# Edge-placement pass of the GNN sort stage: scratch buffers of the repetition count and the Vector engine's waits on its own semaphores

A Trainium2 kernel in raw Bass, reviewed for correctness before it was run.

## The reference

~~~python
import numpy as np
import jax
import jax.numpy as jnp
def _softmax(x, axis=-1):
    return jax.nn.softmax(x, axis=axis)
def _gelu(x):
    return jax.nn.gelu(x, approximate=True)
def _silu(x):
    return jax.nn.silu(x)
def _sigmoid(x):
    return jax.nn.sigmoid(x)
def _layernorm(x, axis=-1, eps=1e-05):
    m = jnp.mean(x, axis=axis, keepdims=True)
    v = jnp.var(x, axis=axis, keepdims=True)
    return (x - m) / jnp.sqrt(v + eps)
def _scatter_add(tgt, idx, src, axis=0):
    return tgt.at[idx].add(src)
def _segment_sum(src, seg, n):
    return jax.ops.segment_sum(src, seg, n)
kernel_name = 'mk_gnn_preln_d2_gnn_r8_a7d9f8'
def setup_inputs(seed: int=0):
    np.random.seed(seed)
    _w = jnp.asarray
    def _rec_inputs():
        import jax
        import jax.numpy as jnp
        _gk = jax.random.key(seed)
        x = -0.0005121 + 1.001 * jax.random.normal(jax.random.fold_in(_gk, 1), (12500, 32), jnp.float32)
        src = jax.random.randint(jax.random.fold_in(_gk, 2), (400000,), 0, 12500, jnp.int32)
        dst = jnp.minimum((12500 * jax.random.uniform(jax.random.fold_in(_gk, 3), (400000,)) ** 2.0).astype(jnp.int32), 99999)
        _o = jnp.argsort(dst, stable=True)
        src = src[_o]
        dst = dst[_o]
        edge_attr_16 = -3.57403e-05 + 0.999761 * jax.random.normal(jax.random.fold_in(_gk, 11), (400000, 16), jnp.float32)
        edge_weight = jax.random.uniform(jax.random.fold_in(_gk, 14), (400000,), jnp.float32, 0.0, 0.999999)
        return (x, src, dst, edge_attr_16, edge_weight)
    x, src, dst, edge_attr_16, edge_weight = _rec_inputs()
    def _L0_gnn_setup():
        import jax, jax.numpy as jnp
        import numpy as np
        N_ATOMS = 12500
        N_EDGES = 37500
        ATOM_DIM = 32
        BOND_DIM = 16
        STEPS = 4
        def _gru_cell(x, h, W_ih, W_hh, b_ih, b_hh):
            gi = x @ W_ih.T + b_ih
            gh = h @ W_hh.T + b_hh
            i_r, i_z, i_n = jnp.split(gi, 3, axis=-1)
            h_r, h_z, h_n = jnp.split(gh, 3, axis=-1)
            r = jax.nn.sigmoid(i_r + h_r)
            z = jax.nn.sigmoid(i_z + h_z)
            n = jnp.tanh(i_n + r * h_n)
            return (1.0 - z) * n + z * h
        key = jax.random.key(seed)
        ks = jax.random.split(key, 8)
        atom_features = jax.random.normal(ks[0], (N_ATOMS, ATOM_DIM), dtype=jnp.float32)
        bond_features = jax.random.normal(ks[1], (N_EDGES, BOND_DIM), dtype=jnp.float32)
        pair_indices = jax.random.randint(ks[2], (N_EDGES, 2), 0, N_ATOMS, dtype=jnp.int64 if jax.config.jax_enable_x64 else jnp.int32)
        W_bond = jax.random.normal(ks[3], (BOND_DIM, ATOM_DIM * ATOM_DIM), dtype=jnp.float32) * 0.05
        b_bond = jnp.zeros((ATOM_DIM * ATOM_DIM,), dtype=jnp.float32)
        W_ih = jax.random.normal(ks[4], (3 * ATOM_DIM, ATOM_DIM), dtype=jnp.float32) * 0.1
        W_hh = jax.random.normal(ks[5], (3 * ATOM_DIM, ATOM_DIM), dtype=jnp.float32) * 0.1
        b_ih = jnp.zeros((3 * ATOM_DIM,), dtype=jnp.float32)
        b_hh = jnp.zeros((3 * ATOM_DIM,), dtype=jnp.float32)
        return {'atom_features': atom_features, 'bond_features': bond_features, 'pair_indices': pair_indices, 'W_bond': W_bond, 'b_bond': b_bond, 'W_ih': W_ih, 'W_hh': W_hh, 'b_ih': b_ih, 'b_hh': b_hh}
    _L0_gnn_all = _L0_gnn_setup()
    _L0_gnn_in = {k: v for k, v in _L0_gnn_all.items() if k in ('W_bond', 'b_bond', 'W_ih', 'W_hh', 'b_ih', 'b_hh')}
    del _L0_gnn_all
    def _L1_gnn_setup():
        import jax, jax.numpy as jnp
        import numpy as np
        N_NODES = 12500
        N_EDGES = 200000
        D_FEAT = 32
        key = jax.random.key(seed)
        k1, k2, k3 = jax.random.split(key, 3)
        x = jax.random.normal(k1, (N_NODES, D_FEAT), dtype=jnp.float32)
        edge_index = jax.random.randint(k2, (2, N_EDGES), 0, N_NODES, dtype=jnp.int64)
        edge_weight = jax.random.uniform(k3, (N_EDGES,), dtype=jnp.float32)
        return {'x': x, 'edge_index': edge_index, 'edge_weight': edge_weight}
    _L1_gnn_all = _L1_gnn_setup()
    _L1_gnn_in = {k: v for k, v in _L1_gnn_all.items() if k in ()}
    del _L1_gnn_all
    return {'x': x, 'src': src, 'dst': dst, 'edge_attr_16': edge_attr_16, 'edge_weight': edge_weight, 'L0_gnn_W_bond': _L0_gnn_in['W_bond'], 'L0_gnn_b_bond': _L0_gnn_in['b_bond'], 'L0_gnn_W_ih': _L0_gnn_in['W_ih'], 'L0_gnn_W_hh': _L0_gnn_in['W_hh'], 'L0_gnn_b_ih': _L0_gnn_in['b_ih'], 'L0_gnn_b_hh': _L0_gnn_in['b_hh']}
def reference(x, src, dst, edge_attr_16, edge_weight, L0_gnn_W_bond, L0_gnn_b_bond, L0_gnn_W_ih, L0_gnn_W_hh, L0_gnn_b_ih, L0_gnn_b_hh):
    import jax
    import jax.numpy as jnp
    def _L0_gnn_ref(atom_features, bond_features, pair_indices, W_bond, b_bond, W_ih, W_hh, b_ih, b_hh):
        import jax, jax.numpy as jnp
        import numpy as np
        N_ATOMS = 12500
        N_EDGES = 37500
        ATOM_DIM = 32
        BOND_DIM = 16
        STEPS = 4
        def _gru_cell(x, h, W_ih, W_hh, b_ih, b_hh):
            gi = x @ W_ih.T + b_ih
            gh = h @ W_hh.T + b_hh
            i_r, i_z, i_n = jnp.split(gi, 3, axis=-1)
            h_r, h_z, h_n = jnp.split(gh, 3, axis=-1)
            r = jax.nn.sigmoid(i_r + h_r)
            z = jax.nn.sigmoid(i_z + h_z)
            n = jnp.tanh(i_n + r * h_n)
            return (1.0 - z) * n + z * h
        n_atoms, d = atom_features.shape
        edge_mats = (bond_features @ W_bond + b_bond).reshape(-1, d, d)
        dst = pair_indices[:, 0]
        nbr = pair_indices[:, 1]
        h = atom_features
        for _ in range(STEPS):
            msg = jnp.einsum('eij,ej->ei', edge_mats, h[nbr])
            agg = jax.ops.segment_sum(msg, dst, num_segments=n_atoms)
            h = _gru_cell(agg, h, W_ih, W_hh, b_ih, b_hh)
        return h
    def _L1_gnn_ref(x, edge_index, edge_weight):
        import jax, jax.numpy as jnp
        import numpy as np
        N_NODES = 12500
        N_EDGES = 200000
        D_FEAT = 32
        num_nodes = x.shape[0]
        row, col = (edge_index[0], edge_index[1])
        deg = jax.ops.segment_sum(jnp.ones_like(edge_weight), col, num_segments=num_nodes)
        deg_inv_sqrt = jnp.where(deg > 0, jax.lax.rsqrt(deg), 0.0)
        norm = deg_inv_sqrt[row] * edge_weight * deg_inv_sqrt[col]
        msgs = x[row] * norm[:, None]
        out = jax.ops.segment_sum(msgs, col, num_segments=num_nodes)
        return out
    edge_index = jnp.stack([src, dst])
    edge_index_t = jnp.stack([src, dst], axis=1)
    h = jnp.maximum(_layernorm(x, axis=-1), 0.0)
    x = x + _L0_gnn_ref(h, edge_attr_16, edge_index_t, L0_gnn_W_bond, L0_gnn_b_bond, L0_gnn_W_ih, L0_gnn_W_hh, L0_gnn_b_ih, L0_gnn_b_hh)
    h = jnp.maximum(_layernorm(x, axis=-1), 0.0)
    x = x + _L1_gnn_ref(h, edge_index, edge_weight)
    return x
_drawn_inputs = setup_inputs
def setup_inputs(seed=0):
    import zlib
    import numpy as np
    out = dict(_drawn_inputs(seed))
    spreads = {'L0_gnn_b_bond': (0.0, 0.1), 'L0_gnn_b_ih': (0.0, 0.1), 'L0_gnn_b_hh': (0.0, 0.1)}
    factors = {}
    for name, (base, spread) in spreads.items():
        noise = np.random.default_rng([zlib.crc32(name.encode()), seed]).standard_normal(out[name].shape)
        drawn = base * np.exp(spread * noise) if base else spread * noise
        out[name] = jnp.asarray(drawn.astype(out[name].dtype))
    for name, factor in factors.items():
        out[name] = (out[name] * factor).astype(out[name].dtype)
    return out
~~~

## The kernel before

This version failed with a data race:

~~~text
RaceCondition: Single-core race (core 0)
WRITE(junk) without proper synchronization with prior op WRITE(junk) which is DVE instruction #843, but this WRITE is only synchronized with DVE instructions through #839.
Prior Instruction I-1668 : DVE TensorScalarPtr wait:S[keys_copied]>=4 out=[dt.bfloat16@junk_set:[[384, 128], [1, 128]], dt.float32@repetitions0_set:[[25, 128], [1, 1]]] in=[dt.float32@key_row0_set:[[3200, 128], [25, 128]], dt.float32@key3_f0_set:[[25, 128], [1, 1]], dt.float32@constants_psum_set+384:[[512, 128], [1, 128]]] op0=AluOpType.is_equal reverse0=False op1=AluOpType.mult reverse1=False apply_transpose=False is_tensor_scalar_addr=False is_scalar_tensor_tensor=True is_tensor_tensor_scan=False negate_second_output=False 
Current Instruction I-1669 : DVE TensorScalarPtr out=[dt.bfloat16@junk_set:[[384, 128], [1, 256]], dt.float32@repetitions0_set+1:[[25, 128], [1, 1]]] in=[dt.float32@key_row0_set:[[3200, 128], [1, 2], [25, 128]], dt.float32@key3_f0_set+1:[[25, 128], [1, 1]], dt.float32@constants_psum_set+256:[[512, 128], [1, 256]]] op0=AluOpType.is_equal reverse0=False op1=AluOpType.mult reverse1=False apply_transpose=False is_tensor_scalar_addr=False is_scalar_tensor_tensor=True is_tensor_tensor_scan=False negate_second_output=False 
~~~

Parts that the change does not touch are left out, as marked.

~~~python
from contextlib import ExitStack
import concourse.bass as bass
from concourse import mybir
F32 = mybir.dt.float32
BF16 = mybir.dt.bfloat16
I32 = mybir.dt.int32
ALU = mybir.AluOpType
ACT = mybir.ActivationFunctionType
AX = mybir.AxisListType
P = 128
STEPS = 4
CH = 4
NQ = 4
QP = P // NQ
CPT = QP // CH
J1 = 25
JG = 5
J2 = 16
J3 = P // CPT
GI = 4
GB = 7
BIG = 1 << 23
EPS = 1e-5
# ... lines 24 to 48 left out
def gnn_program(nc, x, src, dst, attr, weight, w_bond, b_bond, w_ih, w_hh, b_ih, b_hh, out):
    N, D = x.shape
    E = src.shape[0]
    KA = attr.shape[1]
    assert D == 32 and KA == 16 and E % (P * J1) == 0
    HB = up(N, P) // P
    HG = up(HB, GB)
    NG = HG // GB
# ... lines 57 to 62 left out
    QS = T3 * QP
    QC = QS // CH
    NCH = NQ * QC
    FULL = N // P
    REST = N - FULL * P
    NT = J3 * CPT
    NGR = IT3 // GI
    GW = GI * NT
    assert T3 * P < BIG and T2 * P < BIG and HB <= P and HB * D <= 7 * 512 and NT == P and T2 % 4 == 0
    r3 = nc.dram_tensor("edges_by_node", [T3 * P, W3], F32).ap()
    m2 = nc.dram_tensor("messages_by_bucket", [T2 * P, D + 1], F32).ap()
    st = nc.dram_tensor("chunk_sums", [NCH, D], F32).ap()
    ht = nc.dram_tensor("h_table", [HG * P, D], F32).ap()
    gx = nc.dram_tensor("g_by_chunk", [NCH, D], F32).ap()
    gs = nc.dram_tensor("g_of_every_chunk", [NCH, D], F32).ap()
    flags = nc.dram_tensor("carry_flags", [NCH, 1], F32).ap()
    keys_d = nc.dram_tensor("source_keys", [E], F32).ap()
    lo_d_s = nc.dram_tensor("source_low_keys", [E], BF16).ap()
    outer = ExitStack()
    with outer:
        def sem(name):
            return outer.enter_context(nc.semaphore(name))
        def alloc(stack):
            def sb(name, shape, dt=F32):
                return stack.enter_context(nc.sbuf_tensor(name, shape, dt))
            def pb(name, shape, dt=F32):
                return stack.enter_context(nc.psum_tensor(name, shape, dt))
# ... lines 90 to 122 left out
        with ExitStack() as sort:
# ... lines 124 to 304 left out
                    ch(dve.tensor_scalar(ni[:], ni[:], 7, None, ALU.logical_shift_right))
                    ch(dve.tensor_copy(t1[:], ni[:]))
                    ch(dve.tensor_tensor_scan(starts[:], one, t1[:], 0.0, ALU.mult, ALU.add))
                    ch(dve.tensor_tensor(starts[:], starts[:], t1[:], ALU.subtract))
                    product("transpose", ps[0:HB, 0:P], starts[:])
                    ch(dve.tensor_copy(tb[0:HB, :], ps[0:HB, 0:1]))
                    ch(dve.tensor_scalar(starts[:], starts[:], float(P), None, ALU.mult))
                    dve.wait_ge(s_io2, 1)
                    ch(dve.tensor_copy(tile_f[:], tile_i[:]))
                    ch(dve.tensor_scalar(at_or_after[0:HB], tile_f[0:HB], tb[0:HB, 0:1], None, ALU.is_ge))
                    for a, m in spans_of:
                        product(ps[:, 0:m], ones_f[0:HB, :], at_or_after[0:HB, a:a + m])
                        ch(dve.tensor_scalar(hi_t[:, a:a + m], ps[:, 0:m], -1.0, None, ALU.add))
                    ch(dve.tensor_copy(tile_i[0:1, :], hi_t[0:1, :]))
                    four = tile_i[0:1, :].rearrange("p (w k) -> p w k", k=4)
                    for j in (1, 2, 3):
                        ch(dve.tensor_scalar(four[:, :, j], four[:, :, j], 7 * j, None, ALU.logical_shift_left))
                        ch(dve.tensor_tensor(four[:, :, 0], four[:, :, 0], four[:, :, j], ALU.bitwise_or))
                    ch(dve.tensor_copy(pack_d[:].bitcast(F32), four[:, :, 0].bitcast(F32)))
                    nd = node_s[:, 0:HB]
                    ch(dve.tensor_scalar(ni[:], nd, float(CH - 1), None, ALU.add))
                    ch(dve.tensor_scalar(ni[:], ni[:], CH.bit_length() - 1, None, ALU.logical_shift_right))
                    ch(dve.tensor_copy(nchunk[:], ni[:]))
                    product(ps[:, 0:HB], ones_f[:], nchunk[:])
                    ch(dve.tensor_copy(colsum[:], ps[:, 0:HB]))
                    ch(dve.tensor_tensor_scan(first[:], one, colsum[:], 0.0, ALU.mult, ALU.add))
                    ch(dve.tensor_tensor(first[:], first[:], colsum[:], ALU.subtract))
                    product(ps[:, 0:HB], before_f[:], nchunk[:])
                    ch(dve.tensor_tensor(first[:], first[:], ps[:, 0:HB], ALU.add))
                    ch(dve.tensor_scalar(slots[:], first[:], float(CH), None, ALU.mult))
                    ch(dve.memset(has_edges[:], 0.0))
                    ch(dve.memset(last_chunk[:], 0))
                    ch(dve.memset(spans[:], 0.0))
                    ch(dve.tensor_scalar(has_edges[:, 0:HB], nd, 0.5, None, ALU.is_gt))
                    ch(dve.tensor_tensor(t1[:], first[:], nchunk[:], ALU.add))
                    ch(dve.tensor_scalar(t1[:], t1[:], -1.0, 0.0, ALU.add, ALU.max))
                    ch(dve.tensor_copy(last_chunk[:, 0:HB], t1[:]))
                    for q in range(NQ - 1):
                        sp_ = spans[:, q, 0:HB]
                        ch(dve.scalar_tensor_tensor(out=sp_, in0=t1[:], scalar=float(QC * (q + 1)), in1=has_edges[:, 0:HB],
                                                    op0=ALU.is_ge, op1=ALU.mult))
                        ch(dve.scalar_tensor_tensor(out=sp_, in0=first[:], scalar=float(QC * (q + 1)), in1=sp_,
                                                    op0=ALU.is_lt, op1=ALU.mult))
                    ch(dve.tensor_scalar(t1[:], has_edges[:, 0:HB], -float(BIG), float(BIG), ALU.mult, ALU.add))
                    ch(dve.tensor_tensor(t1[:], t1[:], first[:], ALU.add))
                    ch(dve.tensor_copy(flag_at[:], t1[:]))
                    steps_v[0] += ch.n
                @block.tensor
                def _(pe):
                    for n, job in enumerate(jobs):
                        pe.wait_ge(s_pv, n + 1)
                        if job[0] == "transpose":
                            pe.transpose(job[1], job[2], ident_f[:]).then_inc(s_pp, 1)
                        else:
                            pe.matmul(job[0], job[1], job[2], start=True, stop=True).then_inc(s_pp, 1)
            s_ld = [sem(f"edges_loaded{b}") for b in range(2)]
            s_kr = [sem(f"key_rows_loaded{b}") for b in range(2)]
            s_lo = [sem(f"low_key_rows_loaded{b}") for b in range(2)]
            s_row = sem("rows_made")
            s_sc = [sem(f"rows_scattered{b}") for b in range(2)]
            s_v3 = sem("place_chain")
            s_flag = sem("flags_scattered")
            s_init = sem("starts_in_psum")
            s_cst = sem("constants_in_psum")
            s_kv = sem("keys_copied")
            s_oh = sem("src_onehots_built")
            s_obd = sem("dst_onehots_built")
            s_abs = sem("distances_from_low_keys")
            s_ot = sem("transposed_onehots_built")
            s_bx = sem("earlier_of_bucket")
            s_bxr = sem("earlier_of_bucket_read")
            s_bp = sem("bucket_places_summed")
            s_nf = sem("next_free_copied")
            s_add = sem("tiles_added")
            s_look = sem("slots_looked_up")
            s_lr = sem("slots_read")
            s_lk = sem("slots_summed")
            s_rp = sem("repetitions_counted")
            s_place = sem("places_made")
            with ExitStack() as c3:
                sb, pb = alloc(c3)
                S = 5
                NS = J1 // S
                BATCHES = ((0, 2), (2, S))
                NB3 = len(BATCHES)
                at_ = [sb(f"attr{b}", [P, J1, KA]) for b in range(2)]
                wt = [sb(f"weight{b}", [P, J1]) for b in range(2)]
                di = [sb(f"dst{b}", [P, J1], I32) for b in range(2)]
                row = [sb(f"row{b}", [P, J1, W3]) for b in range(2)]
                key_v = [sb(f"key3_{b}", [P, 3, J1], BF16) for b in range(2)]
                key_f = [sb(f"key3_f{b}", [P, J1]) for b in range(2)]
                key_row = [sb(f"key_row{b}", [P, P * J1]) for b in range(2)]
                lo_row = [sb(f"low_key_row{b}", [P, P * J1], BF16) for b in range(2)]
                dist3 = [sb(f"distance3_{b}", [P, S, P], BF16) for b in range(2)]
                ot_f = [sb(f"ot_f{b}", [P, J1, P]) for b in range(2)]
                o_lo = [sb(f"o_lo{b}", [P, J1, P], BF16) for b in range(2)]
                o_hi = [sb(f"o_hi{b}", [P, J1, HB], BF16) for b in range(2)]
                o_bd = sb("o_bd", [P, 2 * J1 + S, HB], BF16)
                neg_part = sb("neg_part", [P, 1])
                nfs = [sb(f"next_free{k}", [P, HB]) for k in range(NB3)]
                junk = sb("junk", [P, 3, P], BF16)
                prod_b = sb("earlier_times_bucket", [P, S, HB])
                prod_l = sb("slots_times_bucket", [P, S, HB])
                rep_ = [sb(f"repetitions{b}", [P, J1]) for b in range(2)]
                look = [sb(f"looked_up{b}", [P, J1]) for b in range(2)]
                bpos = [sb(f"bucket_place{b}", [P, J1]) for b in range(2)]
                place = [sb(f"place{b}", [P, J1], I32) for b in range(2)]
                slot = sb("slot", [P, J1])
                quarter = sb("quarter", [P, J1])
                si = sb("slot_i", [P, J1], I32)
                ti = sb("slot_t", [P, J1], I32)
                plook = [pb(f"plook{k}", [P, 512]) for k in range(2)]
                pcon = pb("constants_psum", [P, 4, P])
                nextf = pb("nextf", [P, 512])
                nextb = pb("nextb", [P, 512])
                block = c3.enter_context(nc.Block())
                LS = QP.bit_length() - 1
                L3 = J3.bit_length() - 1
                L2 = J2.bit_length() - 1
                EI = P * J1
                SW = S * HB
                def bank(ps):
                    return ps[:, 0:SW].rearrange("p (j h) -> p j h", h=HB)
                def dst_tiles(first, n):
                    return o_bd[:, first:first + n, :].rearrange("p j h -> p (j h)")
                @block.sync
                def _(sp):
                    def low_keys(it, b):
                        sp.wait_ge(s_ot, it * NS + NS)
                        hold(sp)
                        sp.dma_start(lo_row[b][:], lo_d_s[bass.ds(it * EI, EI)].unsqueeze(0).broadcast_to([P, EI])).then_inc(s_lo[b], 16)
                    def load(it, b, i):
                        low_keys(it, b)
                        e = bass.ds(it * EI, EI)
                        sp.wait_ge(s_rp, it * NS + NS)
                        hold(sp)
                        sp.dma_start(key_row[b][:], keys_d[e].unsqueeze(0).broadcast_to([P, EI])).then_inc(s_kr[b], 16)
                        sp.wait_ge(s_row, it + 1)
                        hold(sp)
                        sp.dma_start(at_[b][:], attr[e, :].rearrange("(p u) k -> p u k", p=P)).then_inc(s_ld[b], 16)
                        sp.dma_start(wt[b][:], weight[e].rearrange("(p u) -> p u", p=P)).then_inc(s_ld[b], 16)
                        sp.dma_start(di[b][:], dst[e].rearrange("(p u) -> p u", p=P)).then_inc(s_ld[b], 16)
                    pairs(sp, IT1, load)
                    sp.wait_ge(s_ot, IT1 * NS + NS)
                    sp.dma_start(lo_row[IT1 % 2][:], lo_d_s[0:EI].unsqueeze(0).broadcast_to([P, EI])).then_inc(s_lo[IT1 % 2], 16)
                    sp.wait_ge(s_lo[IT1 % 2], 16 * (IT1 // 2 + 1))
                @block.tensor
                def _(pe):
                    pe.matmul(nextf[:, 0:HB], ident_f[:], slots[:], start=True, stop=False, skip_group_check=True)
                    for j in range(S):
                        last = pe.matmul(nextb[:, j * HB:(j + 1) * HB], ident_f[:], starts[:], start=True, stop=False, skip_group_check=True)
                    last.then_inc(s_init, 1)
                    def body(it, b, i, first):
                        for s in range(NS):
                            t = it * NS + s
                            at = b * J1 + s * S
                            if s == 0:
                                pe.wait_ge(s_obd, it + 1)
                            if first and s == 0:
                                for r in range(1, S):
                                    pe.matmul(nextb[:, r * HB:SW], ones_b[:], dst_tiles(0, S - r), start=False, stop=False, skip_group_check=True)
                            else:
                                pe.wait_ge(s_bxr, t)
                                was = at - S if s or b else 2 * J1 - S
                                hold(pe)
                                pe.matmul(nextb[:, 0:SW], rest_b[:], dst_tiles(was, S), start=False, stop=False, skip_group_check=True)
                                for r in range(1, S):
                                    pe.matmul(nextb[:, 0:SW], ones_b[:], dst_tiles(was + r, S), start=False, stop=False, skip_group_check=True)
                            pe.matmul(nextb[:, 0:SW], before_b[:], dst_tiles(at, S), start=False, stop=False,
                                      skip_group_check=True).then_inc(s_bx, 1)
                            if s == 0:
                                pe.wait_ge(s_oh, it * 2 + 2)
                            pe.wait_ge(s_ot, t + 1 + 2 * NS)
                            for k, (j0, j1) in enumerate(BATCHES):
                                pe.wait_ge(s_nf, t * NB3 + k + 1)
                                hold(pe)
                                for j in range(j0, j1):
                                    last = pe.matmul(nextf[:, 0:HB], o_lo[b][:, s * S + j, :], o_hi[b][:, s * S + j, :], start=False, stop=False,
                                                     skip_group_check=True)
                                last.then_inc(s_add, 1)
                                if k == 0:
                                    pe.wait_ge(s_lr, t + 1)
                                    hold(pe)
                                for j in range(j0, j1):
                                    last = pe.matmul(plook[(b + s) % 2][:, j * HB:(j + 1) * HB], ot_f[b][:, s * S + j, :], nfs[k][:],
                                                     start=True, stop=True, skip_group_check=True)
                            last.then_inc(s_look, 1)
                    pairs_after_first(pe, IT1, body)
                @block.scalar
                def _(act):
                    act.sem_inc(s_row, 2)
                    act.sem_inc(s_ot, 2 * NS)
                    act.mul(neg_part[:], part_f[:], -1.0).then_inc(s_abs, 1)
                    act.wait_ge(s_init, 1)
                    def transposed(it, b, i, s):
                        t = it * NS + s
                        if s == 0:
                            act.wait_ge(s_lo[b], i * 16 + 16)
                        by_tile = lo_row[b][:].rearrange("l (p u) -> l u p", u=J1)
                        act.wait_ge(s_abs, t + 1)
                        act.activation(dist3[s % 2][:], by_tile[:, s * S:(s + 1) * S, :], ACT.Abs, bias=neg_part[:, 0:1], scale=1.0).then_inc(s_abs, 1)
                        act.wait_ge(s_abs, t + 2)
                        act.activation(ot_f[b][:, s * S:(s + 1) * S, :], dist3[s % 2][:], ACT.Relu, bias=ones_f[:, 0:1], scale=-1.0).then_inc(s_ot, 1)
                    for s in range(NS):
                        transposed(0, 0, 0, s)
                    def body(it, b, i):
                        for s in range(NS):
                            for k in range(NB3):
                                c = (it * NS + s) * NB3 + k
                                act.wait_ge(s_add, c)
                                act.copy(nfs[k][:], nextf[:, 0:HB]).then_inc(s_nf, 1)
                            transposed(it + 1, 1 - b, i + b, s)
                        act.wait_ge(s_ld[b], i * 48 + 48)
                        act.wait_ge(s_sc[b], i * (16 * J1))
                        act.copy(row[b][:, :, 0:KA], at_[b][:])
                        act.copy(row[b][:, :, W_WEIGHT], wt[b][:])
                        act.copy(row[b][:, :, W_DST].bitcast(I32), di[b][:])
                        act.add(row[b][:, :, W_LO_D], of(lo_d, it), 1.0).then_inc(s_row, 1)
                    pairs(act, IT1, body)
                @block.vector
                def _(dve):
                    KP = 18
                    c0 = Chain(dve, s_v3)
                    c0(dve.memset(row[0][:, :, W_ONE], 1.0))
                    c0(dve.memset(row[1][:, :, W_ONE], 1.0))
                    c0(dve.tensor_scalar(pcon[:, 0, :], iota1_f[:], -1.0, None, ALU.add))
                    c0(dve.memset(pcon[:, 1:3, :], 1.0))
                    c0(dve.tensor_copy(pcon[:, 3, :], after_b[:]))
                    base = c0.n
                    dve.sem_inc(s_lr, 2)
                    dve.sem_inc(s_rp, 2 * NS)
                    dve.sem_inc(s_place, 2)
                    dve.wait_ge(s_init, 1)
                    def take_keys(it, b):
                        for n, key in enumerate((lo_s, hi_s, hi_d)):
                            dve.tensor_copy(key_v[b][:, n, :], of(key, it)).then_inc(s_kv, 1)
                        dve.wait_ge(s_kv, it * 4 + 3)
                        dve.scalar_tensor_tensor(out=key_f[b][:], in0=key_v[b][:, 1, :], scalar=float(P), in1=key_v[b][:, 0, :],
                                                 op0=ALU.mult, op1=ALU.add).then_inc(s_kv, 1)
                    def equal(out, n, width, key):
                        return dve.tensor_tensor(out, pcon[:, 0, 0:width].unsqueeze(1).broadcast_to([P, n, width]),
                                                 key.unsqueeze(2).broadcast_to([P, n, width]), ALU.is_equal)
                    def build_dst(it, b):
                        if b == 0:
                            equal(o_bd[:, 2 * J1:, :], S, HB, key_v[b][:, 2, 0:S])
                        equal(o_bd[:, b * J1:(b + 1) * J1, :], J1, HB, key_v[b][:, 2, :]).then_inc(s_obd, 1)
                    def build_lo(it, b):
                        equal(o_lo[b][:], J1, P, key_v[b][:, 0, :]).then_inc(s_oh, 1)
                    def build_hi(it, b):
                        equal(o_hi[b][:], J1, HB, key_v[b][:, 1, :]).then_inc(s_oh, 1)
                    builds = (take_keys, build_dst, build_lo, build_hi)
                    def place_r3_a(ch, b):
                        ch(dve.tensor_tensor(slot[:], look[b][:], rep_[b][:], ALU.add))
                        ch(dve.tensor_scalar(quarter[:], slot[:], float(QS), None, ALU.is_ge))
                        for q in (2, 3):
                            ch(dve.scalar_tensor_tensor(out=quarter[:], in0=slot[:], scalar=float(q * QS), in1=quarter[:],
                                                        op0=ALU.is_ge, op1=ALU.add))
                        ch(dve.scalar_tensor_tensor(out=si[:], in0=quarter[:], scalar=-float(QS), in1=slot[:],
                                                    op0=ALU.mult, op1=ALU.add))
                    def place_r3_b(ch, b):
                        ch(dve.tensor_scalar(ti[:], si[:], LS, J3 - 1, ALU.logical_shift_right, ALU.bitwise_and))
                        ch(dve.tensor_copy(slot[:], ti[:]))
                        ch(dve.scalar_tensor_tensor(out=quarter[:], in0=quarter[:], scalar=float(QP * J3), in1=slot[:],
                                                    op0=ALU.mult, op1=ALU.add))
                    def place_r3_c(ch, b):
                        ch(dve.tensor_scalar(ti[:], si[:], QP - 1, L3, ALU.bitwise_and, ALU.logical_shift_left))
                        ch(dve.tensor_scalar(si[:], si[:], LS + L3, 7 + L3, ALU.logical_shift_right, ALU.logical_shift_left))
                        ch(dve.tensor_tensor(si[:], si[:], ti[:], ALU.bitwise_or))
                        ch(dve.tensor_copy(slot[:], si[:]))
                        ch(dve.tensor_tensor(place[b][:], slot[:], quarter[:], ALU.add))
                    def place_m2_a(ch, b):
                        ch(dve.tensor_copy(si[:], bpos[b][:]))
                        ch(dve.tensor_scalar(ti[:], si[:], 7, J2 - 1, ALU.logical_shift_right, ALU.bitwise_and))
                    def place_m2_b(ch, b):
                        pos = row[b][:, :, W_POS_D].bitcast(I32)
                        ch(dve.tensor_scalar(pos, si[:], P - 1, L2, ALU.bitwise_and, ALU.logical_shift_left))
                        ch(dve.tensor_tensor(ti[:], ti[:], pos, ALU.bitwise_or))
                        ch(dve.tensor_scalar(si[:], si[:], 7 + L2, 7 + L2, ALU.logical_shift_right, ALU.logical_shift_left))
                        dve.tensor_tensor(pos, si[:], ti[:], ALU.bitwise_or).then_inc(s_place, 1)
                    stages = (place_r3_a, place_r3_b, place_r3_c, place_m2_a, place_m2_b)
                    def place_stage(n, ch, it, b, i):
                        if n == 0:
                            dve.wait_ge(s_lk, it * NS + NS)
                            dve.wait_ge(s_bp, it * NS + NS)
                            dve.wait_ge(s_rp, it * NS + 3 * NS)
                            dve.wait_ge(s_sc[b], i * (16 * J1))
                            dve.wait_ge(s_place, it + 2)
                        stages[n](ch, b)
                    take_keys(0, 0)
                    dve.wait_ge(s_kv, 4)
                    for n in (1, 2, 3):
                        builds[n](0, 0)
                    def body(it, b, i, first):
                        ch = Chain(dve, s_v3, (it - 1) * KP + base) if not first else None
                        by_tile = key_row[b][:].rearrange("l (p u) -> l u p", u=J1)
                        for s in range(NS):
                            t = it * NS + s
                            tiles = slice(s * S, (s + 1) * S)
                            dve.wait_ge(s_bx, t + 1)
                            if s == 0:
                                dve.wait_ge(s_obd, it + 1)
                            dve.tensor_tensor(prod_b[:], bank(nextb), o_bd[:, b * J1 + s * S:b * J1 + s * S + S, :], ALU.mult).then_inc(s_bxr, 1)
                            if s == 0:
                                dve.wait_ge(s_kr[b], i * 16 + 16)
                                dve.wait_ge(s_kv, it * 4 + 4)
                            for j0, j1 in BATCHES:
                                for j in range(j0, j1):
                                    u, m = s * S + j, j - j0 + 1
                                    last = dve.scalar_tensor_tensor(out=junk[:, 0:m, :], in0=by_tile[:, u - m + 1:u + 1, :], scalar=key_f[b][:, u:u + 1],
                                                                    in1=pcon[:, 4 - m:4, :], op0=ALU.is_equal, op1=ALU.mult,
                                                                    accum_out=rep_[b][:, u:u + 1])
                            last.then_inc(s_rp, 1)
                            dve.wait_ge(s_bxr, t + 1)
                            dve.tensor_reduce(bpos[b][:, tiles], prod_b[:], AX.X, ALU.add).then_inc(s_bp, 1)
                            if s == 1:
                                dve.wait_ge(s_kv, it * 4 + 8)
                            if s < len(builds):
                                builds[s](it + 1, 1 - b)
                            dve.wait_ge(s_look, t + 1)
                            if s == 0:
                                dve.wait_ge(s_oh, it * 2 + 2)
                            dve.tensor_tensor(prod_l[:], bank(plook[(b + s) % 2]), o_hi[b][:, tiles, :], ALU.mult).then_inc(s_lr, 1)
                            if not first:
                                place_stage(s, ch, it - 1, 1 - b, i + b - 1)
                            dve.wait_ge(s_lr, t + 3)
                            dve.tensor_reduce(look[b][:, tiles], prod_l[:], AX.X, ALU.add).then_inc(s_lk, 1)
                        assert first or ch.n == KP, ch.n
                    pairs_after_first(dve, IT1, body)
                    last = IT1 - 1
                    ch = Chain(dve, s_v3, last * KP + base)
                    for n in range(len(stages)):
                        place_stage(n, ch, last, last % 2, last // 2)
                @block.gpsimd
                def _(pool):
                    for h in range(HB):
                        pool.indirect_dma_start(
                            out=flags, out_offset=bass.IndirectOffsetOnAxis(ap=flag_at[:, h:h + 1], axis=0),
                            in_=zrow[:], in_offset=None, bounds_check=NCH - 1, oob_is_err=False).then_inc(s_flag, 16)
                    def scatter(it, b, i):
                        pool.wait_ge(s_row, it + 3)
                        pool.wait_ge(s_place, it + 3)
                        hold(pool)
                        for u in range(J1):
                            pool.indirect_dma_start(
                                out=r3, out_offset=bass.IndirectOffsetOnAxis(ap=place[b][:, u:u + 1], axis=0),
                                in_=row[b][:, u, :], in_offset=None).then_inc(s_sc[b], 16)
                    pairs(pool, IT1, scatter)
                    pool.wait_ge(s_sc[0], 16 * J1 * ((IT1 + 1) // 2))
                    pool.wait_ge(s_sc[1], 16 * J1 * (IT1 // 2))
                    pool.wait_ge(s_flag, 16 * HB)
        lay = ExitStack()
        with lay:
            sb, _ = alloc(lay)
            cat = sb("agg_h_one", [P, HG, 2 * D + 2])
            wb = sb("w_bond_blocks", [P, K1, P])
            wx = sb("w_gru", [2 * D + 2, 4 * D])
            mask4 = sb("chunk_of_row", [P, CPT])
            mean = sb("mean", [P, HG])
            var = sb("var", [P, HG])
            dis = sb("deg_inv_sqrt", [P, HG])
            s_x = sem("x_loaded")
            s_xz = sem("x_cleared")
            s_w = sem("weights_loaded")
            s_wz = sem("weights_cleared")
            s_sq = sem("sqrt_wanted")
            s_sqd = sem("sqrt_done")
            s_h0 = sem("h0_stored")
            s_ln = [0]
            def norm_relu(dve, ch, xin, xout, tmp):
                ch(dve.tensor_reduce(mean[:], xin, AX.X, ALU.add))
                ch(dve.tensor_scalar(mean[:], mean[:], 1.0 / D, None, ALU.mult))
                ch(dve.tensor_tensor(tmp, xin, mean[:].unsqueeze(2).broadcast_to([P, HG, D]), ALU.subtract))
                ch(dve.tensor_tensor(xout, tmp, tmp, ALU.mult))
                ch(dve.tensor_reduce(var[:], xout, AX.X, ALU.add))
                ch(dve.tensor_scalar(var[:], var[:], 1.0 / D, EPS, ALU.mult, ALU.add))
                dve.sem_inc(s_sq, 1)
                s_ln[0] += 1
                dve.wait_ge(s_sqd, s_ln[0])
                ch(dve.reciprocal(mean[:], var[:]))
                ch(dve.tensor_tensor(tmp, tmp, mean[:].unsqueeze(2).broadcast_to([P, HG, D]), ALU.mult))
                ch(dve.tensor_scalar(xout, tmp, 0.0, None, ALU.max))
            def node_rows(table, rows):
                return table[0:rows].rearrange("(h l) d -> l h d", l=P)
            with ExitStack() as c6:
                sb, pb = alloc(c6)
                wl = sb("w_bond_rows", [P, K1, D])
                wlt = sb("w_bond_cols", [P, K1, D])
                wg = sb("w_gru_rows", [2 * D, 3, D])
                wgt = sb("w_gru_cols", [2 * D, 3, D])
                xs = sb("x_nodes", [P, HG, D])
                tmp = sb("ln_tmp", [P, HG, D])
                pn = sb("pn", [P, 1])
                pni = sb("pni", [P, 1], I32)
                block = c6.enter_context(nc.Block())
                @block.sync
                def _(sp):
                    sp.wait_ge(s_xz, 1)
                    n = 1
                    sp.dma_start(xs[:, 0:FULL, :], node_rows(x, FULL * P)).then_inc(s_x, 16)
                    if REST:
                        sp.dma_start(xs[0:REST, FULL, :], x[FULL * P:N, :]).then_inc(s_x, 16)
                        n = 2
                    sp.wait_ge(s_wz, 1)
                    for q in range(NQ):
                        rows = wl[q * D:(q + 1) * D]
                        sp.dma_start(rows[:, 0:KA, :], w_bond.rearrange("k (i j) -> i k j", j=D)).then_inc(s_w, 16)
                        sp.dma_start(rows[:, KA, :], b_bond.rearrange("(i j) -> i j", j=D)).then_inc(s_w, 16)
                    sp.dma_start(wg[0:D], w_ih.rearrange("(b g) j -> g b j", g=D)).then_inc(s_w, 16)
                    sp.dma_start(wg[D:2 * D], w_hh.rearrange("(b g) j -> g b j", g=D)).then_inc(s_w, 16)
                    sp.dma_start(wx[2 * D:2 * D + 1, 0:3 * D], b_ih.rearrange("(a g) -> a g", a=1)).then_inc(s_w, 16)
                    sp.dma_start(wx[2 * D + 1:2 * D + 2, 0:2 * D], b_hh[0:2 * D].rearrange("(a g) -> a g", a=1)).then_inc(s_w, 16)
                    sp.dma_start(wx[2 * D + 1:2 * D + 2, 3 * D:4 * D], b_hh[2 * D:3 * D].rearrange("(a g) -> a g", a=1)).then_inc(s_w, 16)
                    sp.wait_ge(s_xz, 2)
                    sp.dma_start(node_rows(ht, HG * P), cat[:, :, D:2 * D]).then_inc(s_h0, 16)
                    sp.wait_ge(s_h0, 16)
                @block.scalar
                def _(act):
                    act.wait_ge(s_sq, 1)
                    act.sqrt(var[:], var[:]).then_inc(s_sqd, 1)
                @block.vector
                def _(dve):
                    ch = Chain(dve, s_cv, steps_v[0])
# ... lines 727 to 776 left out
            GPB = 2
            NB = J3 // GPB
            RING = 4
            KC = K1 * CPT
            with ExitStack() as c7:
# ... lines 782 to 865 left out
                def _(dve):
                    K = 2 * (NQ - 1) * NG + 3 * NG
# ... lines 868 to 1069 left out
            with ExitStack() as c8:
# ... lines 1071 to 1088 left out
                MP = 5
# ... lines 1090 to 1243 left out
            with ExitStack() as c9:
# ... lines 1245 to 1251 left out
                G = J2 // 4
# ... lines 1253 to 1296 left out
_INS = ["x", "src", "dst", "edge_attr_16", "edge_weight", "L0_gnn_W_bond", "L0_gnn_b_bond", "L0_gnn_W_ih",
        "L0_gnn_W_hh", "L0_gnn_b_ih", "L0_gnn_b_hh"]
def kernel(**inputs):
# ... lines 1300 to 1305 left out
    for name in _INS:
        a = _np.ascontiguousarray(inputs[name])
        arrays[f"in_{name}_dram"] = a
        args.append(nc.dram_tensor(f"in_{name}_dram", a.shape, _mybir.dt.from_np(a.dtype), kind="ExternalInput").ap())
    shape = inputs["x"].shape
    args.append(nc.dram_tensor("out_0_dram", shape, _mybir.dt.float32, kind="ExternalOutput").ap())
# ... lines 1312 to 1315 left out
~~~

## The change

Each step of five edge tiles counts, for every edge, the earlier edges of its batch with the same source key, using compare-and-multiply instructions that keep only their accumulator output. The change gives each of the five instructions its own scratch tile, so they can run back to back without a wait between them. Before the scratch tiles and the two product tiles are written again, the Vector engine waits on `s_rp`, `s_bp` and `s_lk` for the previous step.

~~~diff
--- before.py
+++ after.py
@@ -401,9 +401,9 @@
                 o_hi = [sb(f"o_hi{b}", [P, J1, HB], BF16) for b in range(2)]
                 o_bd = sb("o_bd", [P, 2 * J1 + S, HB], BF16)
                 neg_part = sb("neg_part", [P, 1])
                 nfs = [sb(f"next_free{k}", [P, HB]) for k in range(NB3)]
-                junk = sb("junk", [P, 3, P], BF16)
+                junk = [sb(f"junk{j}", [P, 3, P], BF16) for j in range(S)]
                 prod_b = sb("earlier_times_bucket", [P, S, HB])
                 prod_l = sb("slots_times_bucket", [P, S, HB])
                 rep_ = [sb(f"repetitions{b}", [P, J1]) for b in range(2)]
                 look = [sb(f"looked_up{b}", [P, J1]) for b in range(2)]
@@ -602,16 +602,18 @@
                             tiles = slice(s * S, (s + 1) * S)
                             dve.wait_ge(s_bx, t + 1)
                             if s == 0:
                                 dve.wait_ge(s_obd, it + 1)
+                            dve.wait_ge(s_bp, t)
                             dve.tensor_tensor(prod_b[:], bank(nextb), o_bd[:, b * J1 + s * S:b * J1 + s * S + S, :], ALU.mult).then_inc(s_bxr, 1)
                             if s == 0:
                                 dve.wait_ge(s_kr[b], i * 16 + 16)
                                 dve.wait_ge(s_kv, it * 4 + 4)
+                            dve.wait_ge(s_rp, t + 2 * NS)
                             for j0, j1 in BATCHES:
                                 for j in range(j0, j1):
                                     u, m = s * S + j, j - j0 + 1
-                                    last = dve.scalar_tensor_tensor(out=junk[:, 0:m, :], in0=by_tile[:, u - m + 1:u + 1, :], scalar=key_f[b][:, u:u + 1],
+                                    last = dve.scalar_tensor_tensor(out=junk[j][:, 0:m, :], in0=by_tile[:, u - m + 1:u + 1, :], scalar=key_f[b][:, u:u + 1],
                                                                     in1=pcon[:, 4 - m:4, :], op0=ALU.is_equal, op1=ALU.mult,
                                                                     accum_out=rep_[b][:, u:u + 1])
                             last.then_inc(s_rp, 1)
                             dve.wait_ge(s_bxr, t + 1)
@@ -622,8 +624,9 @@
                                 builds[s](it + 1, 1 - b)
                             dve.wait_ge(s_look, t + 1)
                             if s == 0:
                                 dve.wait_ge(s_oh, it * 2 + 2)
+                            dve.wait_ge(s_lk, t)
                             dve.tensor_tensor(prod_l[:], bank(plook[(b + s) % 2]), o_hi[b][:, tiles, :], ALU.mult).then_inc(s_lr, 1)
                             if not first:
                                 place_stage(s, ch, it - 1, 1 - b, i + b - 1)
                             dve.wait_ge(s_lr, t + 3)
~~~

## The check

The check is the build for the chip, then a run in the instruction-level simulator with its race detector on. The run must end, and the outputs must be finite and agree with the reference within bounds. The ways it can end:

A. it passes
B. a data race: two accesses to the same memory (SBUF, PSUM or DRAM) that nothing orders, a PSUM bank conflict among them
C. a semaphore race: a wait that different increments can meet, or an increment or clear that is not ordered with a wait and can change what the wait sees
D. deadlock or hang: instructions wait on each other for ever, whether the build finds the cycle, the simulator stops, or the run times out
E. NaN or inf turns up in an output or on the way
F. wrong values: finite, but they differ from the reference by more than the check allows
G. a read of memory that was never written or still holds another tile's data, or an access out of bounds
H. the build refuses the kernel: no space, an operand or instruction that the hardware rules do not allow, or a check of the builder such as low-precision accumulation
I. the chip stops the program with an error

## The review, before the run

**Scratch tiles.** The reported race was `junk` written by DVE #843 and again by #844, with DVE known complete only through #839. #839 fits the `build_dst` instruction behind `dve.wait_ge(s_obd, it + 1)`, so one semaphore covers every earlier DVE instruction. The five instructions of a step now write `junk[0]` to `junk[4]` and five different `rep_` columns. Widths are m = 1, 2 for batch (0,2) and 1, 2, 3 for (2,5), which fits `[P, 3, P]`.

**Reuse across steps.** `s_rp` starts at 2·NS = 10 and gains one per step. `dve.wait_ge(s_rp, t + 2 * NS)` therefore needs exactly steps 0 to t-1, which also protects `rep_` and `key_f`. It cannot block: t = 0 is met by `sem_inc`.

**prod_b and prod_l.** `s_bp >= t` and `s_lk >= t` are met by step t-1's reductions, which precede these waits in program order. The reads after the writes still wait on `s_bxr >= t+1` and `s_lr >= t+3`.

**Key tiles and one-hots on DVE.**
- `take_keys(it+1)` writes `key_v[1-b]` and `key_f[1-b]` after `s_rp` proves iteration it-1 finished. `s_kv` counts four per iteration, matching +3, +4 and +8.
- `build_dst(it+1)` at s = 1 follows `s_bx` of that step. PE's wrap reads (tiles 20–28, or 45–53) belong to s = 0, so they are done.
- `build_lo` and `build_hi` follow iteration it-1's last `s_look`.

**Placement.** The stages hold 5+3+5+2+3 = 18 chained operations, equal to `KP`. `s_place >= it+2` protects `si` and `ti`. `s_sc[b] >= i*400` protects `place` and `row`.

**PE and ACT.**
- `plook` alternates with t, and `s_lr >= t+1` means step t-2 was read.
- `nfs[k]` is overwritten only after an `s_add` that follows its last PE read.
- `dist3[0]` is used at s = 4 and again at the next s = 0. The chain ACT copy → `s_nf` → PE → `s_add` → ACT orders that pair.
- `ot_f[1-b]` is rewritten after `s_add >= 2t+1`, which follows the last lookup of iteration it-1.

**DMA.** `lo_row`, `key_row` and `at_` reloads wait for iteration it-2. With 125 iterations, the extra `lo_row[1]` load brings its semaphore to 63·16, as ACT's last trip needs.

**Space.** The change adds 3072 bytes per partition. The visible tiles of this block sum to about 115 KiB, against about 208 KiB usable by the Trainium skill's "SBUF — State Buffer". The outer tiles are not all shown, but there is slack. PSUM use stays at five banks.

**Numerics.** Scratch values are 0 or 1. The accumulator is fp32 and counts at most 384. Keys stay below 2^14.

**Least trusted place.** The unchanged initialisation of `nextb` issues five matmuls with `start=True, stop=False, skip_group_check=True` into column blocks of one bank. The Trainium skill's "PSUM — Partial Sum Buffer" says a starting matmul clears the written-bits of the whole 2 KiB bank.

Under that rule only block 4 keeps its bits. The next `start=False` matmuls would then overwrite `starts` in blocks 0 to 3, giving finite but wrong bucket places. A start on the first block alone would avoid this. The outcome depends on whether the simulator clears the bank or only the written elements. The code suggests this layout has already been exercised, but no visible line closes the question.

Two smaller doubts remain. `take_keys(125)` reads `of(key, 125)`, whose padding is not shown. The later blocks are also unseen, and the failed run stopped before reaching them.

The changed lines close the reported hazard, and no other unordered pair was found in this block.

A 0.58, B 0.13, C 0.02, D 0.03, E 0.02, F 0.16, G 0.03, H 0.02, I 0.01

Forecast: A

## The result

The version failed with a data race.

~~~text
RaceCondition: Single-core race (core 0)
WRITE(messages_by_bucket) without proper synchronization with prior op WRITE(messages_by_bucket) that updates messages_scattered0 to 16, but this WRITE only waited on messages_scattered0 >= 0. Both are SDMA packets (numbered per (queue, engine) ring, over the whole run, in the order their producers registered them): prior is packet #17537 on SWDGE queue 0 (qPoolDynamic) engine 1; current is packet #17538 on SWDGE queue 0 (qPoolDynamic) engine 4: different SDMA engines of one queue, and nothing but a waited semaphore orders packets across engines. Remedy: wait the earlier DMA's semaphore before [cut]
Prior Instruction I-8722 :  PL DMACopy out=[dt.float32@messages_by_bucket_set:[[33, 413696], [1, 33]]] in=[dt.float32@ms0_set:[[528, 128], [1, 33]], dt.int32@ix0_set:[[16, 128], [1, 1]], R[Pool_val_413695_8720]] queue=qPoolDynamic mode=Copy oob_is_err=False cce_op=AluOpType.bypass single_packet=False ant_dge_precooked=False  update:S[messages_scattered0]+=16
Current Instruction I-8725 :  PL DMACopy out=[dt.float32@messages_by_bucket_set:[[33, 413696], [1, 33]]] in=[dt.float32@ms0_set+33:[[528, 128], [1, 33]], dt.int32@ix0_set+1:[[16, 128], [1, 1]], R[Pool_val_413695_8723]] queue=qPoolDynamic mode=Copy oob_is_err=False cce_op=AluOpType.bypass single_packet=False ant_dge_precooked=False  update:S[messages_scattered0]+=16
~~~

## The repair

A later version passed the same check. Against the failing version:

~~~diff
--- before.py
+++ after.py
@@ -445,21 +445,20 @@
                         sp.dma_start(wt[b][:], weight[e].rearrange("(p u) -> p u", p=P)).then_inc(s_ld[b], 16)
                         sp.dma_start(di[b][:], dst[e].rearrange("(p u) -> p u", p=P)).then_inc(s_ld[b], 16)
                     pairs(sp, IT1, load)
                     sp.wait_ge(s_ot, IT1 * NS + NS)
                     sp.dma_start(lo_row[IT1 % 2][:], lo_d_s[0:EI].unsqueeze(0).broadcast_to([P, EI])).then_inc(s_lo[IT1 % 2], 16)
                     sp.wait_ge(s_lo[IT1 % 2], 16 * (IT1 // 2 + 1))
                 @block.tensor
                 def _(pe):
                     pe.matmul(nextf[:, 0:HB], ident_f[:], slots[:], start=True, stop=False, skip_group_check=True)
-                    for j in range(S):
-                        last = pe.matmul(nextb[:, j * HB:(j + 1) * HB], ident_f[:], starts[:], start=True, stop=False, skip_group_check=True)
-                    last.then_inc(s_init, 1)
+                    pe.matmul(bank(nextb), ident_f[:], starts[:].unsqueeze(1).broadcast_to([P, S, HB]), start=True, stop=False,
+                              skip_group_check=True).then_inc(s_init, 1)
                     def body(it, b, i, first):
                         for s in range(NS):
                             t = it * NS + s
                             at = b * J1 + s * S
                             if s == 0:
                                 pe.wait_ge(s_obd, it + 1)
                             if first and s == 0:
                                 for r in range(1, S):
                                     pe.matmul(nextb[:, r * HB:SW], ones_b[:], dst_tiles(0, S - r), start=False, stop=False, skip_group_check=True)
~~~

## Why

The race is real, but it comes from wrong scatter addresses. Those come from the initialisation of `nextb`, which the change did not touch:

`for j in range(S):`
`last = pe.matmul(nextb[:, j * HB:(j + 1) * HB], ident_f[:], starts[:], start=True, stop=False, skip_group_check=True)`

HB is 98 (12500 nodes rounded up to 12544, over 128), so five blocks fill 490 columns of one bank. A starting matmul clears the written-bits of the whole bank on the quadrants it writes (here all four), not only those of its own columns. After the fifth, only block 4 (columns 392 to 489) has its bits set. Blocks 0 to 3 still hold `starts` as data, but their bits are clear.

On the first step, `nextb[:, r * HB:SW]` with r = 1 and `start=False` meets clear bits in blocks 1, 2 and 3. It overwrites them, and `starts` is lost there. In block 4 it adds. The `before_b` matmul on `nextb[:, 0:SW]` then overwrites block 0. From there on everything accumulates, so the loss lasts for all 125 iterations.

`starts` is the first place of each destination bucket in `messages_by_bucket`. Without it, four tiles in five get only the count of earlier edges in their own bucket. That is about 320,000 of 400,000 edges, with places running from 0 in every bucket. With `dst` drawn as 12500·u², the fullest bucket expects about 40,000 edges, so the 320,000 share at most roughly 40,000 rows. `place_m2_a` and `place_m2_b` only permute the bits of the place, one to one, so equal places give equal rows. They are stored in `row[b][:, :, W_POS_D]`.

The message stage, left out above, issues several scatters into `messages_by_bucket` under one semaphore. The tool shows two in sequence, reading index columns `ix0_set` and `ix0_set+1`, where the second "only waited on messages_scattered0 >= 0". That is sound only while scatters that nothing orders name distinct rows. Once two packets name the same row on engines 1 and 4, nothing orders them, and the tool reports B before any output is compared.

The placement stage scatters to `r3` in the same way, 25 DMAs with no wait between them, and this run reported nothing there. That fits a detector that goes by the rows actually written.

The repair replaces the loop by one matmul over `bank(nextb)`, with `starts[:].unsqueeze(1).broadcast_to([P, S, HB])` as the moving operand. 490 columns fit the 512 limit. One start clears the bank once and then sets the bits of all five blocks, so every later `start=False` matmul adds onto `starts`. No wait was added to the scatters and the version passed. This cures the cause. The tool's suggested wait would have ordered the two writes, but one message would still overwrite the other (not run).

The scratch tiles and the `s_bp`, `s_rp` and `s_lk` waits have nothing to do with this race. The fault stood in the earlier version too, whose run stopped at the `junk` race first.

Two things are not settled. How `ix0` is formed from the stored place is not printed, so that link is inferred from the buffer names and from the repair. Which pair of edges collided is not known.

## On a chip

Yes. The Trainium skill's "PSUM — Partial Sum Buffer" reports the bank-wide clearing as measured on trn2, with wrong numbers and no error, so the same bucket places would be lost. Messages would then overwrite each other in DRAM, and even a fixed order of the scatters would leave only one of them in a shared row.

## The review in hindsight

The review named the cause exactly: "Under that rule only block 4 keeps its bits. The next `start=False` matmuls would then overwrite `starts` in blocks 0 to 3". It still forecast A, and it placed this fault under F.

Two steps went wrong. First, it discounted the doubt with "The code suggests this layout has already been exercised", though it granted that no visible line closed the question. Nothing showed that. The only earlier run shown had stopped at the `junk` race inside this very block, before any bucket place was used. The skill page it cited states the bank-wide clear as measured, so the suspicion had a rule behind it and no line against it.

Second, it ended at "finite but wrong bucket places" without asking what a bucket place is for. `place_m2_b` writes it into `W_POS_D` as an integer, and `m2` is declared with `T2 * P` rows, so it is very likely an address. The visible scatter to `r3` shows how this kernel writes by address: many indirect DMAs with no wait between them, safe only for distinct rows. Duplicate addresses in that pattern are a race before they are a wrong value. The message stage is left out, so certainty there was not available, but its weight belonged on B.

Its checks of the changed lines held: the run reported no further race on those tiles.

## What to carry to other kernels

When several groups share a PSUM bank and are later accumulated onto, count the starting matmuls per bank and quadrant. Each one clears the written-bits of the whole bank on the quadrants it writes, so a later `start=False` matmul adds onto the group started last there and overwrites the seeds of the earlier ones.

Follow a wrong number to its use. If it becomes a scatter index, the first symptom can be a race between DMAs that were unordered because their rows were meant to be distinct, and the cure is in the arithmetic rather than in a wait.

A version that failed early has tested nothing behind the point where it stopped.
